# A change to a kernel

A Trainium2 kernel in Tile for eight cores. Each change is traced through the code before it is run; then its result is given, and at the end why.

## The inputs

From the reference program:

~~~python
kernel_name = 'mk_adaln_ffn_d2_seqx_r4_87d449'
~~~

The reference program's inputs, by name, type and shape, before any split over the cores:

~~~text
x: bfloat16 [64, 64, 1024]
cond_128: bfloat16 [64, 128]
fside_S_0: bfloat16 [64]
L0_cond_weight: bfloat16 [64, 16, 9]
L0_cond_c_weight: bfloat16 [64, 128]
L0_ffn_weight: bfloat16 [1024, 1024]
L1_cond_W0: bfloat16 [128, 128]
L1_cond_b0: bfloat16 [128]
L1_cond_W1: bfloat16 [128, 128]
L1_cond_b1: bfloat16 [128]
L1_cond_W2: bfloat16 [128, 8]
L1_cond_b2: bfloat16 [8]
L1_cond_weight: bfloat16 [8, 64, 64, 1]
L1_cond_bias_k: bfloat16 [8, 64]
L1_ffn_W: bfloat16 [1024, 1024]
L1_ffn_b: bfloat16 [1024]
L1_ffn_A: bfloat16 [1024, 32]
L1_ffn_Bmat: bfloat16 [32, 1024]
L1_ffn_LiMEs: bfloat16 [8, 32]
~~~

## The kernel

This version passes the check below. Parts that the changes do not touch are left out, as marked.

~~~python
import numpy as np
import ml_dtypes
from concourse import mybir, bass
from concourse.libnrt import get_dma_mask_from_physical, logical_to_physical_core_id, PhysicalAddress
ALL = ("core_a", "core_b", "hbm")
BF = mybir.dt.bfloat16
F16 = mybir.dt.float16
F32 = mybir.dt.float32
OP = mybir.AluOpType
AF = mybir.ActivationFunctionType
AX = mybir.AxisListType
ET = mybir.EngineType
G = [list(range(8))]
MAGIC = 1536.0
def input_shard_spec():
    return {
        "x": (ALL, None, None),
        "cond_128": (ALL, None),
        "L0_ffn_weight": (ALL, None),
        "L1_ffn_W": (None, ALL),
        "L1_ffn_A": (ALL, None),
    }
def consts():
    c = np.zeros((128, 128 + 128 + 2), np.float32)
    c[:, 0:128] = np.eye(128)
    for i in range(128):
        c[i | 1, 128 + i] = 1.0
    for o in range(128):
        c[o, 256 + (o // 16) % 2] = 1.0
    return c.astype(ml_dtypes.bfloat16)
def kernel(tc, ins, outs):
    nc = tc.nc
    out = outs[0]
    x = ins["x"]
    cnt = [0]
    pe, dve, act, pool, sp = nc.tensor, nc.vector, nc.scalar, nc.gpsimd, nc.sync
    with tc.sbuf_pool(name="sb", bufs=1) as P, tc.psum_pool(name="ps", bufs=8) as PS:
        def sb(shape, dt, name):
            return P.tile(shape, dt, name=name)
        def ps(shape, dt=F32):
            cnt[0] += 1
            n = 1
            for s in shape[1:]:
                n *= s
            full = PS.tile([128, 512 if dt == F32 else 1024], dt, name=f"bank{cnt[0]}", tag="bank")
            v = full[0:shape[0], 0:n]
            if len(shape) == 3:
                v = v.rearrange("p (a b) -> p a b", a=shape[1])
            elif len(shape) == 4:
                v = v.rearrange("p (a b c) -> p a b c", a=shape[1], b=shape[2])
            return v
        cst = sb([128, 258], BF, "cst")
        selT = sb([8, 512], BF, "selT")
        colsb = sb([128, 3], BF, "colsb")
        cols = sb([128, 3], F32, "cols")
        BB = sb([128, 1024], BF, "BB")
        LM = sb([128, 32], BF, "LM")
        LMT = sb([32, 8], BF, "LMT")
        xres = sb([128, 4, 1024], BF, "xres")
        identb = cst[:, 0:128]
        dup = cst[:, 128:256]
        gmask = cst[:, 256:258]
        identh = sb([128, 128], F16, "identh")
        identf = sb([128, 128], F32, "identf")
        zpT = sb([128, 512], BF, "zpT")
        ones8 = sb([128, 128], BF, "ones8")
        ones2 = sb([128, 128], F32, "ones2")
# ... lines 68 to 71 left out
        ag2 = sb([128, 512], BF, "ag2")
        cs2 = sb([128, 128], BF, "cs2")
# ... lines 74 to 77 left out
        wTs = sb([128, 512], BF, "wTs")
# ... lines 79 to 81 left out
        dg = sb([128, 2], F32, "dg")
        mine = sb([128, 2], F32, "mine")
        every = sb([128, 8, 2], F32, "every")
        g0 = sb([128, 8, 1024], BF, "g0")
        g1 = sb([128, 8, 1024], BF, "g1")
        g0v = g0[:].rearrange("p r (k o) -> p r k o", k=8)
        bank1 = {}
        def g1mm(t, q, ks=range(8)):
            if 0 in ks:
                bank1[t, q] = ps([128, 512])
            pg = bank1[t, q]
            for k in ks:
                pe.matmul(out=pg.rearrange("p (r o) -> p r o", r=4), lhsT=xqT[:, k, t * 128:(t + 1) * 128],
                          rhs=g0v[:, 4 * q:4 * q + 4, k, :], start=(k == 0), stop=(k == 7))
        def x1ev(t, q):
            dve.scalar_tensor_tensor(out=x1[:, t, q * 512:(q + 1) * 512], in0=bank1.pop((t, q)), scalar=asc[:, t:t + 1],
                                     in1=xres[:, t, q * 512:(q + 1) * 512], op0=OP.mult, op1=OP.add)
        def g1q(t, j, ks=range(8)):
            if 0 in ks:
                bank1[t, 'q', j] = ps([128, 256])
            for k in ks:
                pe.matmul(out=bank1[t, 'q', j].rearrange("p (r o) -> p r o", r=2), lhsT=xqT[:, k, t * 128:(t + 1) * 128],
                          rhs=g0v[:, 2 * j:2 * j + 2, k, :], start=(k == 0), stop=(k == 7))
        def x1evq(t, j):
            dve.scalar_tensor_tensor(out=x1[:, t, j * 256:(j + 1) * 256], in0=bank1.pop((t, 'q', j)), scalar=asc[:, t:t + 1],
                                     in1=xres[:, t, j * 256:(j + 1) * 256], op0=OP.mult, op1=OP.add)
        bankh = {}
        def hmm(t, q):
            p1 = bankh[t, q] = ps([128, 4, 128])
            for k in range(4):
                kk = 4 * q + k
                pe.matmul(out=p1[:, k], lhsT=x1[:, t, kk * 128:(kk + 1) * 128],
                          rhs=bd[:, t].rearrange("p h o -> p (h o)"), start=True, stop=True)
        def hev(t, q):
            tsl = slice(t * 128, (t + 1) * 128)
            dve.tensor_tensor(out=h1T[:, 4 * q:4 * q + 4, tsl], in0=bankh.pop((t, q)),
                              in1=aggb[:, tsl].unsqueeze(1).to_broadcast([128, 4, 128]), op=OP.add)
        bank2 = {}
        def g2mm(t, lo, hi, ks=range(8)):
            if 0 in ks:
                bank2[t, lo] = ps([128, hi - lo])
            for k in ks:
                pe.matmul(out=bank2[t, lo], lhsT=h1T[:, k, t * 128:(t + 1) * 128],
                          rhs=g1[:, k, lo:hi], start=(k == 0), stop=False)
        with tc.sbuf_pool(name="early", bufs=1) as E:
            def eb(shape, dt, name):
                return E.tile(shape, dt, name=name)
            w0 = eb([128, 1024], BF, "w0")
            wcv = eb([64, 16, 9], BF, "wcv")
            cwn = eb([64, 128], BF, "cwn")
            cond = eb([8, 128], BF, "cond")
            xs = eb([128, 4, 1032], BF, "xs")
            w1 = eb([128, 8, 128], BF, "w1")
            w8n = eb([8, 128], BF, "w8n")
            L0w = eb([128, 128], BF, "L0w")
            L1w = eb([128, 128], BF, "L1w")
            L2w = eb([128, 8], BF, "L2w")
            b2b = eb([8, 8], BF, "b2b")
            wkn = eb([128, 4, 2, 64], BF, "wkn")
            bk = eb([8, 64], BF, "bk")
            mp = eb([128, 8, 48], BF, "mp")
            mr = eb([128, 8, 48], BF, "mr")
            pv = eb([128, 2, 48], BF, "pv")
            m1f = eb([128, 48], F32, "m1f")
            warm = eb([128, 512], BF, "warm")
            tiny = eb([128, 1], F32, "tiny")
            gmf = eb([128, 2], F32, "gmf")
            wbd = eb([64, 9, 4, 2, 16], BF, "wbd")
            wmm = eb([128, 2], F32, "wmm")
            wsc = eb([128, 1], F32, "wsc")
            winv = eb([128, 1], F32, "winv")
            wq16 = eb([128, 1024], F16, "wq16")
            wdq = eb([128, 1024], BF, "wdq")
            wT0 = eb([128, 8, 128], BF, "wT0")
            wT1 = eb([128, 8, 128], BF, "wT1")
            gv = eb([128, 8, 96], BF, "gv")
            condT = eb([128, 8], BF, "condT")
            cwT = eb([128, 2, 64], BF, "cwT")
            AT = eb([32, 128], BF, "AT")
# ... lines 161 to 180 left out
            cdram = nc.inline_tensor(ca, name="cst_dram")
            xsrc = x.rearrange("(t h) (b c) l -> t c (h b) l", t=4, b=2)
            fs = ins["fside_S_0"][:].unsqueeze(1)
            wkv = ins["L1_cond_weight"].rearrange("k o i u -> (k o) (i u)").rearrange("(a p) i -> p a i", p=128)
            xrv = x.rearrange("n c l -> (n c) l").rearrange("(t p) l -> p t l", p=128)
            with tc.collective(replica_groups=G, shared_outs=[g0[:], mr[:], gv[:], g1[:], every[:]], sems=5) as cc, tc.manual_schedule():
                def bcast(dst, src, i):
                    return cc.remote_dma_broadcast_einops(dst, src, remote_sem=cc.sems[i], repeat="R p c -> S p R c")
                for hh in range(2):
                    sp.dma_start(out=w0[:, hh * 512:(hh + 1) * 512], in_=ins["L0_ffn_weight"][:, hh * 512:(hh + 1) * 512])
                act.dma_start(out=cst[:], in_=cdram[:, :])
                act.dma_start(out=wcv[:], in_=ins["L0_cond_weight"][:, :, :])
                dve.memset(LM[:], 0.0)
                dve.memset(tiny[:], 0.0)
                dve.memset(warm[:], 0.0)
                act.activation(out=tiny[:], in_=tiny[:], func=AF.Gelu)
                def ldx(eng, t, lo, hi):
                    eng.dma_start(out=xs[t * 32:(t + 1) * 32, :, 4 + lo:4 + hi], in_=xsrc[t, :, :, lo:hi])
                for t in (2, 3):
                    ldx(act, t, 0, 520)
                pwarm = ps([128, 512])
                for _ in range(76):
                    pe.matmul(out=pwarm[:, 0:64], lhsT=warm[:, 0:128], rhs=warm[:, 0:64], start=True, stop=True)
                pool.dma_start(out=cond[:], in_=ins["cond_128"][:, :])
                pool.dma_start(out=cwn[:], in_=ins["L0_cond_c_weight"][:, :])
                for t in (0, 1):
                    ldx(sp, t, 0, 520)
                sp.dma_start(out=L0w[:], in_=ins["L1_cond_W0"][:, :])
                for t in range(4):
                    ldx(sp, t, 520, 1024)
                for h in range(2):
                    pool.dma_start(out=colsb[h * 64:(h + 1) * 64, 0:1], in_=fs)
                pool.dma_start(out=colsb[:, 1:2], in_=ins["L1_cond_b0"][:].unsqueeze(1))
                pool.dma_start(out=colsb[:, 2:3], in_=ins["L1_cond_b1"][:].unsqueeze(1))
                pool.dma_start(out=wkn[:, :, 0, :], in_=wkv)
                pool.dma_start(out=w8n[:], in_=ins["L1_ffn_W"][0:8, :])
                pool.dma_start(out=pv[:, 1, 0:32], in_=ins["L1_ffn_A"][:, :])
                sp.dma_start(out=L1w[:], in_=ins["L1_cond_W1"][:, :])
                sp.dma_start(out=L2w[:], in_=ins["L1_cond_W2"][:, :])
                sp.dma_start(out=b2b[:], in_=ins["L1_cond_b2"][:].partition_broadcast(8))
                sp.dma_start(out=LM[0:8], in_=ins["L1_ffn_LiMEs"][:, :])
                sp.dma_start(out=bk[:], in_=ins["L1_cond_bias_k"][:, :])
                sp.dma_start(out=w1[:], in_=ins["L1_ffn_W"].rearrange("(a p) d -> p a d", p=128))
                dve.memset(xs[:, :, 0:4], 0.0)
                dve.memset(xs[:, :, 1028:1032], 0.0)
                dve.memset(bd[:], 0.0)
                dve.memset(ones8[:], 1.0)
                dve.memset(ones2[:], 1.0)
                for hh in range(2):
                    if hh:
                        dve.tensor_copy(out=gmf[:], in_=gmask)
                    dve.tensor_reduce(out=wmm[:, hh:hh + 1], in_=w0[:, hh * 512:(hh + 1) * 512], axis=AX.X, op=OP.max, apply_absolute_value=True)
                for g in range(2):
                    act.activation(out=wbd[:, :, :, g, :],
                                   in_=wcv[:].rearrange("o i t -> o t i").unsqueeze(2).to_broadcast([64, 9, 4, 16]),
                                   func=AF.Copy, scale=gmf[0:64, g:g + 1])
                dve.tensor_scalar(out=wsc[:], in0=wmm[:, 0:1], scalar1=wmm[:, 1:2], scalar2=1.0 / 127.0, op0=OP.max, op1=OP.mult)
                dve.reciprocal(out=winv[:], in_=wsc[:])
                dve.tensor_scalar(out=wq16[:], in0=w0[:], scalar1=winv[:], scalar2=MAGIC, op0=OP.mult, op1=OP.add)
                for hh in range(2):
                    hs = slice(hh * 512, (hh + 1) * 512)
                    dve.tensor_scalar(out=wdq[:, hs], in0=wq16[:, hs], scalar1=MAGIC, scalar2=wsc[:], op0=OP.subtract, op1=OP.mult)
                pcw = ps([128, 9, 64], BF)
                for t in range(9):
                    pe.transpose(out=pcw[:, t], in_=wbd[:, t].rearrange("o r g i -> o (r g i)"), identity=cst[0:64, 0:64])
                act.activation(out=wconv[:], in_=pcw, func=AF.Copy)
                pcd = ps([128, 136], BF)
                pe.transpose(out=pcd[:, 0:8], in_=cond[:], identity=cst[0:8, 0:8])
                pe.transpose(out=pcd[:, 8:72], in_=cwn[:], identity=cst[0:64, 0:64])
                pt = [ps([128, 4, 128], BF) for _ in range(2)]
                for k in range(4):
                    pe.transpose(out=pt[0][:, k], in_=wdq[:, k * 128:(k + 1) * 128], identity=identb)
                dve.tensor_copy(out=condT[:], in_=pcd[:, 0:8])
                dve.tensor_copy(out=cwT[:], in_=pcd[:, 8:72].unsqueeze(1).to_broadcast([128, 2, 64]))
                dve.tensor_copy(out=wT0[:, 0:4], in_=pt[0])
                for k in range(4):
                    pe.transpose(out=pt[1][:, k], in_=wdq[:, (4 + k) * 128:(5 + k) * 128], identity=identb)
                dve.tensor_copy(out=wT0[:, 4:8], in_=pt[1])
                i0 = bcast(g0[:], wT0[:].rearrange("p k o -> p (k o)"), 0)
                for lo, hi in ((32, 64), (64, 128)):
                    pool.memset(BB[lo:hi], 0.0)
                    pool.memset(zpT[lo:hi], 0.0)
                pool.memset(zpT[32:33], 1.0)
                pool.memset(cs2[:], 0.0)
                pool.memset(ag2[:], 1.0)
                pool.memset(y8[:], 0.0)
                pool.memset(dg[:], 0.0)
                pool.memset(wTs[:], 0.0)
                sp.dma_start(out=BB[32:33], in_=ins["L1_ffn_b"][:].unsqueeze(0))
                sp.dma_start(out=BB[0:32], in_=ins["L1_ffn_Bmat"][:, :])
                sp.dma_start(out=cs2[1:2, 32:40], in_=ins["L1_ffn_b"][0:8].unsqueeze(0))
                act.activation(out=cols[:], in_=colsb[:], func=AF.Copy)
                dve.tensor_copy(out=selT[:].rearrange("k (n o) -> k n o", n=8), in_=cst[0:8, 0:8].unsqueeze(2).to_broadcast([8, 8, 64]))
                dve.tensor_copy(out=wkn[:, :, 1], in_=wkn[:, :, 0])
                def f_ctx():
                    pctx = ps([128, 8])
                    pe.matmul(out=pctx, lhsT=cwT[:].rearrange("d h o -> d (h o)"), rhs=condT[:], start=True, stop=True)
                    for h in range(2):
                        sl = slice(h * 64, (h + 1) * 64)
                        dve.tensor_scalar(out=cb[sl], in0=pctx[sl].rearrange("p (t h) -> p t h", h=2)[:, :, h],
                                          scalar1=cols[sl, 0:1], scalar2=None, op0=OP.add)
                    dve.tensor_copy(out=identh[:], in_=identb)
                    dve.tensor_copy(out=identf[:], in_=identb)
                def f_mlp1():
                    ph = ps([128, 8])
                    pe.matmul(out=ph, lhsT=L0w[:], rhs=condT[:], start=True, stop=True)
                    act.activation(out=h1s[:], in_=ph, func=AF.Gelu, bias=cols[:, 1:2])
                def f_mlp2():
                    ph2 = ps([128, 8])
                    pe.matmul(out=ph2, lhsT=L1w[:], rhs=h1s[:], start=True, stop=True)
                    act.activation(out=h2s[:], in_=ph2, func=AF.Gelu, bias=cols[:, 2:3])
                def f_small():
                    psm = ps([128, 144], BF)
                    pe.transpose(out=psm[:, 0:8], in_=w8n[:], identity=cst[0:8, 0:8])
                    pe.transpose(out=psm[0:32, 8:16], in_=LM[0:8], identity=cst[0:8, 0:8])
                    pe.transpose(out=psm[0:32, 16:144], in_=pv[:, 1, 0:32], identity=identb)
                    dve.tensor_copy(out=LMT[:], in_=psm[0:32, 8:16])
                    dve.tensor_copy(out=AT[:], in_=psm[0:32, 16:144])
                    dve.tensor_copy(out=pv[:, 1, 32:40], in_=psm[:, 0:8])
                def f_ali():
                    pal = ps([128, 8])
                    pe.matmul(out=pal, lhsT=AT[:], rhs=LMT[:], start=True, stop=True)
                    dve.tensor_copy(out=pv[:, 1, 40:48], in_=pal)
                def f_logits():
                    pl = ps([8, 8])
                    pe.matmul(out=pl, lhsT=h2s[:], rhs=L2w[:], start=True, stop=True)
                    dve.tensor_tensor(out=lg[:], in0=pl, in1=b2b[:], op=OP.add)
                    dve.tensor_reduce(out=lm[:], in_=lg[:], axis=AX.X, op=OP.max, negate=True)
                def f_soft():
                    act.activation(out=le[:], in_=lg[:], func=AF.Exp, bias=lm[:])
                def f_soft2():
                    dve.tensor_reduce(out=ls[:], in_=le[:], axis=AX.X, op=OP.add)
                    dve.reciprocal(out=ls[:], in_=ls[:])
                    dve.tensor_scalar(out=att[:], in0=le[:], scalar1=ls[:], scalar2=None, op0=OP.mult)
                def f_m1():
                    pm1 = ps([128, 8, 48])
                    for k in range(8):
                        pe.matmul(out=pm1[:, k], lhsT=wdq[:, k * 128:(k + 1) * 128], rhs=pv[:, 1], start=True, stop=True)
                    bankm.append(pm1)
                bankm = []
                def mev():
                    act.activation(out=mp[:], in_=bankm[0], func=AF.Copy)
                def f_wk():
                    pwk = ps([128, 4, 128], BF)
                    for a in range(4):
                        pe.transpose(out=pwk[:, a], in_=wkn[:, a].rearrange("p h i -> p (h i)"), identity=identb)
                    act.activation(out=wkT[:].rearrange("p k o -> p (k o)"), in_=pwk.rearrange("p a b -> p (a b)"), func=AF.Copy)
                def f_att():
                    pat = ps([8, 8], BF)
                    pe.transpose(out=pat, in_=att[:], identity=cst[0:8, 0:8])
                    pab = ps([128, 4, 8])
                    for t in range(4):
                        pe.matmul(out=pab[:, t], lhsT=selT[:, t * 128:(t + 1) * 128], rhs=att[:], start=True, stop=True)
                    dve.tensor_copy(out=attbc[:], in_=pab)
                    dve.tensor_copy(out=attT[:], in_=pat)
                banka = []
                def f_agg():
                    pabb = ps([128, 512])
                    for n in range(8):
                        pe.matmul(out=pabb[:, n * 64:(n + 1) * 64], lhsT=attT[:, n:n + 1].to_broadcast([8, 128]), rhs=bk[:], start=True, stop=True)
                    banka.append(pabb)
                def aggev():
                    act.activation(out=ag2[0:1], in_=banka[0][0:1], func=AF.Copy)
                    act.activation(out=aggb[:], in_=banka[0], func=AF.Copy)
                bankx = {}
                def xtr(s):
                    px = bankx[s] = ps([128, 8, 128], BF)
                    for k in range(8):
                        pe.transpose(out=px[:, k], in_=xs[:, s, 4 + k * 128:4 + (k + 1) * 128], identity=identb)
                def evt(s):
                    act.activation(out=xT[:, :, :, s, :], in_=bankx[s].rearrange("p k (t c) -> p k t c", t=4), func=AF.Copy)
                def conv(pc, q, tap, ts):
                    for t in ts:
                        for s in range(4):
                            b = s % 2
                            pe.matmul(out=pc[t][s * 32:(s + 1) * 32],
                                      lhsT=wconv[t * 32:(t + 1) * 32, tap, b * 32:(b + 1) * 32],
                                      rhs=xs[t * 32:(t + 1) * 32, s, q * 512 + tap:q * 512 + tap + 512],
                                      start=(tap == 0), stop=(tap == 8), tile_position=(t * 32, s * 32))
                def yev(pc, t, q):
                    act.activation(out=y[:, t, q * 512:(q + 1) * 512], in_=pc[t], func=AF.Identity, bias=cb[:, t:t + 1])
                def yevd(pc, t, q):
                    dve.tensor_scalar(out=y[:, t, q * 512:(q + 1) * 512], in0=pc[t], scalar1=cb[:, t:t + 1], scalar2=None, op0=OP.add)
                def red(t, q):
                    dve.tensor_reduce(out=am[:, t, q:q + 1], in_=y[:, t, q * 512:(q + 1) * 512], axis=AX.X, op=OP.max, apply_absolute_value=True)
                def scl(t):
                    dve.tensor_scalar(out=asc[:, t:t + 1], in0=am[:, t, 0:1], scalar1=am[:, t, 1:2], scalar2=1.0 / 127.0, op0=OP.max, op1=OP.mult)
                def rcp(t):
                    dve.reciprocal(out=ainv[:, t:t + 1], in_=asc[:, t:t + 1])
                def qnt(t, eng=dve):
                    if eng is act:
                        act.activation(out=q16[:, t], in_=y[:, t], func=AF.Copy, scale=ainv[:, t:t + 1], bias=MAGIC)
                        return
                    dve.tensor_scalar(out=q16[:, t], in0=y[:, t], scalar1=ainv[:, t:t + 1], scalar2=MAGIC, op0=OP.mult, op1=OP.add)
                bankq = {}
                def qtr(t):
                    px = bankq[t] = ps([128, 8, 128], F16)
                    for k in range(8):
                        pe.transpose(out=px[:, k], in_=q16[:, t, k * 128:(k + 1) * 128], identity=identh[:])
                def qev(t, eng, ks=slice(0, 8)):
                    o = xqT[:, ks, t * 128:(t + 1) * 128]
                    if eng is dve:
                        dve.tensor_scalar(out=o, in0=bankq[t][:, ks], scalar1=-MAGIC, scalar2=None, op0=OP.add)
                    else:
                        act.activation(out=o, in_=bankq[t], func=AF.Copy, bias=-MAGIC)
                fills = {6: (f_mlp2, f_wk)}
                f_ctx()
                f_mlp1()
                pc0 = [ps([128, 512]) for _ in range(4)]
                for tap in range(9):
                    conv(pc0, 0, tap, range(4))
                    for f in fills.get(tap, ()):
                        f()
                f_small()
                f_logits()
                xtr(0)
                f_ali()
                yev(pc0, 0, 0)
                yevd(pc0, 1, 0)
                yev(pc0, 2, 0)
                yev(pc0, 3, 0)
                red(0, 0)
                f_soft()
                red(1, 0)
                f_soft2()
                evt(0)
                pc1 = [ps([128, 512]) for _ in range(4)]
                for tap in range(9):
                    conv(pc1, 1, tap, range(4))
                red(2, 0)
                f_att()
                f_m1()
                pool.tensor_tensor(out=tmp[:], in0=wkT[:].unsqueeze(1).to_broadcast([128, 4, 8, 64]),
                                   in1=attbc[:].unsqueeze(3).to_broadcast([128, 4, 8, 64]), op=OP.mult)
                yev(pc1, 0, 1)
                yev(pc1, 1, 1)
                mev()
                yev(pc1, 2, 1)
                yev(pc1, 3, 1)
                pool.dma_start(out=xres[:, 0:2], in_=xrv[:, 0:2])
                i1 = cc.remote_dma_broadcast_einops(mr[:], mp[:], remote_sem=cc.sems[1], rearrange="R P S F -> S P R F")
                cc.wait_inc(cc.sems[1], i1, acquire=[mr[:]])
                xtr(1)
                evt(1)
                red(0, 1)
                scl(0)
                rcp(0)
                qnt(0)
                red(1, 1)
                xtr(2)
                evt(2)
                f_agg()
                xtr(3)
                qtr(0)
                pt1 = ps([128, 8, 128], BF)
                for a in range(8):
                    pe.transpose(out=pt1[:, a], in_=w1[:, a], identity=identb)
                qev(0, dve, slice(0, 4))
                qev(0, dve, slice(4, 8))
                scl(1)
                rcp(1)
                qnt(1, act)
                evt(3)
                act.activation(out=wT1[:], in_=pt1, func=AF.Copy)
                dve.tensor_reduce(out=m1f[:], in_=mr[:].rearrange("p r c -> p c r"), axis=AX.X, op=OP.add)
                dve.tensor_copy(out=pv[:, 0], in_=m1f[:])
                pool.tensor_tensor(out=tmp[:, :, 0:4], in0=tmp[:, :, 0:4], in1=tmp[:, :, 4:8], op=OP.add)
                i4 = bcast(gv[:], pv[:].rearrange("p a b -> p (a b)"), 4)
                cc.wait_inc(cc.sems[4], i4, acquire=[gv[:]])
                pool.tensor_tensor(out=tmp[:, :, 0:2], in0=tmp[:, :, 0:2], in1=tmp[:, :, 2:4], op=OP.add)
                for h in range(2):
                    sl = slice(h * 64, (h + 1) * 64)
                    pool.tensor_tensor(out=bd[sl, :, h, :], in0=tmp[sl, :, 0], in1=tmp[sl, :, 1], op=OP.add)
                red(2, 1)
                scl(2)
                rcp(2)
                qnt(2)
                red(3, 0)
                red(3, 1)
                scl(3)
                rcp(3)
                qnt(3)
                i2 = bcast(g1[:], wT1[:].rearrange("p k o -> p (k o)"), 2)
                pool.dma_start(out=xres[:, 2:4], in_=xrv[:, 2:4])
                cc.wait_inc(cc.sems[0], i0, acquire=[g0[:]])
                cc.wait_inc(cc.sems[2], i2, acquire=[g1[:]])
                g1mm(0, 0)
                qtr(1)
                qev(1, act)
                aggev()
                g1mm(0, 1, range(0, 4))
                qtr(2)
                qev(2, dve)
                x1ev(0, 0)
                pcs = ps([128, 48])
                for k in range(8):
                    pe.matmul(out=pcs, lhsT=ones8[:], rhs=gv[:, k, 48:96], start=(k == 0), stop=(k == 7))
                act.activation(out=cs2[0:1, 0:48], in_=pcs[0:1], func=AF.Copy)
                pzx = ps([128, 4, 48])
                for t in range(4):
# ... lines 481 to 487 left out
                def zq(t):
                    for k in range(8):
                        pe.matmul(out=pzq[t // 2][:, t % 2], lhsT=xqT[:, k, t * 128:(t + 1) * 128], rhs=gv[:, k, 0:48], start=(k == 0), stop=(k == 7))
                def y8f(t):
                    dve.scalar_tensor_tensor(out=y8[:, t, 0:48], in0=pzq[t // 2][:, t % 2], scalar=asc[:, t:t + 1], in1=y8s[:, t], op0=OP.mult, op1=OP.add)
                pzt = ps([128, 512])
                pn = ps([128, 4, 16])
                def bias():
                    for t in range(4):
                        pe.matmul(out=pn[:, t], lhsT=ag2[:, t * 128:(t + 1) * 128], rhs=cs2[:, 32:48], start=(t == 0), stop=False)
                    pe.matmul(out=pzt, lhsT=cs2[:], rhs=ag2[:], start=True, stop=False)
                def zmixn(t):
                    pe.matmul(out=pn[:, t], lhsT=bd[:, t].rearrange("p h o -> p (h o)"), rhs=y8[:, t, 32:48], start=False, stop=(t == 3))
                def zmixt(t):
                    pe.matmul(out=pzt[:, t * 128:(t + 1) * 128], lhsT=y8[:, t], rhs=bd[:, t].rearrange("p h o -> p (h o)"), start=False, stop=(t == 3))
# ... lines 503 to 525 left out
                i3 = bcast(every[:], mine[:], 3)
                cc.wait_inc(cc.sems[3], i3, acquire=[every[:]])
                x1ev(0, 1)
                g1mm(1, 0, range(7, 8))
# ... lines 530 to 539 left out
        with tc.sbuf_pool(name="late", bufs=1) as E:
            def eb(shape, dt, name):
                return E.tile(shape, dt, name=name)
# ... lines 543 to 551 left out
            def b48(ap):
                return ap.to_broadcast([128, 4, 8])
            def finish(t, lo, hi):
                pg = bank2.pop((t, lo))
                pe.matmul(out=pg, lhsT=zpT[:, t * 128:(t + 1) * 128], rhs=BB[:, lo:hi], start=False, stop=True)
                dve.tensor_tensor(out=o[:, t, lo:hi], in0=pg, in1=x1[:, t, lo:hi], op=OP.add)
            def sA():
                dve.tensor_reduce(out=sc[:], in_=every[:].rearrange("p r s -> p s r"), axis=AX.X, op=OP.max)
                dve.tensor_scalar(out=sc[:], in0=sc[:], scalar1=1e-6, scalar2=2.0, op0=OP.max, op1=OP.mult)
                dve.reciprocal(out=sc[:], in_=sc[:])
                dve.tensor_scalar(out=d[:], in0=hd[:, :, 1], scalar1=sc[:, 1:2], scalar2=None, op0=OP.mult)
                dve.scalar_tensor_tensor(out=l[:, :, 0:8], in0=hd[:, :, 0], scalar=sc[:, 0:1], in1=d[:], op0=OP.mult, op1=OP.add)
                for t in range(4):
                    dve.max(out=top[:, t], in_=l[:, t, 0:8])
                dve.tensor_tensor(out=l[:, :, 0:8], in0=l[:, :, 0:8], in1=b48(top[:, :, 0:1]), op=OP.subtract)
                dve.tensor_tensor(out=l[:, :, 8:9], in0=top[:, :, 1:2], in1=top[:, :, 0:1], op=OP.subtract)
                act.activation(out=l[:], in_=l[:], func=AF.Exp)
            def sB():
                dve.tensor_reduce(out=rs[:], in_=l[:, :, 0:8], axis=AX.X, op=OP.add)
                dve.tensor_tensor(out=d[:], in0=l[:, :, 0:8], in1=b48(l[:, :, 8:9]), op=OP.subtract)
                dve.reciprocal(out=rs[:], in_=rs[:])
                dve.tensor_tensor(out=d[:], in0=d[:], in1=b48(rs[:].unsqueeze(2)), op=OP.mult)
                act.activation(out=d[:], in_=d[:], func=AF.Exp, scale=-2.0)
                dve.tensor_tensor(out=p[:], in0=l[:, :, 0:8], in1=b48(rs[:].unsqueeze(2)), op=OP.mult)
            def sC():
                dve.tensor_scalar(out=d[:], in0=d[:], scalar1=1.0, scalar2=None, op0=OP.add)
                dve.reciprocal(out=d[:], in_=d[:])
                dve.tensor_tensor(out=p[:], in0=p[:], in1=d[:], op=OP.mult)
                dve.tensor_reduce(out=rs[:], in_=p[:], axis=AX.X, op=OP.add)
                dve.tensor_scalar(out=rs[:], in0=rs[:], scalar1=1e-9, scalar2=None, op0=OP.add)
                dve.reciprocal(out=rs[:], in_=rs[:])
                dve.tensor_tensor(out=wgt[:], in0=p[:], in1=b48(rs[:].unsqueeze(2)), op=OP.mult)
            def sD(a, b):
                pw = ps([8, (b - a) * 128])
                for t in range(a, b):
                    pe.matmul(out=pw[:, (t - a) * 128:(t - a + 1) * 128], lhsT=wgt[:, t], rhs=dup, start=True, stop=True)
                act.activation(out=wTs[0:8, a * 128:b * 128], in_=pw, func=AF.Copy)
            def sE(a, b):
                pp = ps([32, (b - a) * 128])
                pe.matmul(out=pp, lhsT=LM[:], rhs=wTs[:, a * 128:b * 128], start=True, stop=True)
                dve.scalar_tensor_tensor(out=zpT[0:32, a * 128:b * 128], in0=pp, scalar=0.5, in1=zT[:, a * 128:b * 128], op0=OP.mult, op1=OP.mult)
# ... lines 593 to 658 left out
            with tc.collective(replica_groups=G, shared_outs=[gat[:]], sems=19) as cc:
                for arm in tc.SwitchCoreId(engines=[ET.Pool, ET.SP], n=128):
                    rank = arm.logical % 8
                    base = arm.logical - rank
                    if rank == 0:
                        cc.wait_entry_barrier(synchronizes=[gat[:]])
                        for i, (t, lo, hi, groups) in enumerate(pieces):
                            sp.dma_start(out=outv[0, t, :, lo:hi], in_=o[:, t, lo:hi])
                            for j, grp in enumerate(groups):
                                inc = 0
                                for r in grp:
                                    phr = logical_to_physical_core_id(base + r, 0, trn_type="TRN2")
                                    inc += bin(get_dma_mask_from_physical(phr, arm.pa.phys)).count("1")
                                cc.wait_inc(cc.sems[first[i] + j], inc, acquire=[gat[:, grp[0] - 1:grp[-1], t, lo:hi]])
                                sp.dma_start(out=outv[grp[0]:grp[-1] + 1, t, :, lo:hi].rearrange("r p l -> p r l"),
                                             in_=gat[:, grp[0] - 1:grp[-1], t, lo:hi])
# ... lines 675 to 682 left out
~~~

## The check

Each version is built for the chip and then run in the instruction-level simulator with its race detector on. The run must end, and the outputs must be finite and agree with the reference within bounds. A version can fail by a data race, a semaphore race, a deadlock, NaN or inf, wrong values, a read of memory that it has not written, or a refusal by the build. The simulator fills memory that was never written with NaN and refuses most reads of bytes that still belong to an earlier tile. Tile gives a tile its slot at its first write; tiles of one tag take their slots in the order in which the code first writes them, while other ready work may be reordered; a deadlock over slots is found when the kernel is built.

## Change 1, to the kernel above

~~~diff
--- before.py
+++ after.py
@@ -146,7 +146,6 @@
             warm = eb([128, 512], BF, "warm")
             tiny = eb([128, 1], F32, "tiny")
             gmf = eb([128, 2], F32, "gmf")
-            wbd = eb([64, 9, 4, 2, 16], BF, "wbd")
             wmm = eb([128, 2], F32, "wmm")
             wsc = eb([128, 1], F32, "wsc")
             winv = eb([128, 1], F32, "winv")
@@ -186,26 +185,23 @@
             with tc.collective(replica_groups=G, shared_outs=[g0[:], mr[:], gv[:], g1[:], every[:]], sems=5) as cc, tc.manual_schedule():
                 def bcast(dst, src, i):
                     return cc.remote_dma_broadcast_einops(dst, src, remote_sem=cc.sems[i], repeat="R p c -> S p R c")
-                for hh in range(2):
-                    sp.dma_start(out=w0[:, hh * 512:(hh + 1) * 512], in_=ins["L0_ffn_weight"][:, hh * 512:(hh + 1) * 512])
+                def ldx(eng, t, lo, hi):
+                    eng.dma_start(out=xs[t * 32:(t + 1) * 32, :, 4 + lo:4 + hi], in_=xsrc[t, :, :, lo:hi])
+                act.dma_start(out=wcv[:], in_=ins["L0_cond_weight"][:, :, :])
+                ldx(sp, 0, 0, 520)
                 act.dma_start(out=cst[:], in_=cdram[:, :])
-                act.dma_start(out=wcv[:], in_=ins["L0_cond_weight"][:, :, :])
-                dve.memset(LM[:], 0.0)
+                ldx(sp, 2, 0, 520)
+                ldx(act, 1, 0, 520)
+                ldx(sp, 3, 0, 520)
                 dve.memset(tiny[:], 0.0)
                 dve.memset(warm[:], 0.0)
+                dve.memset(LM[:], 0.0)
                 act.activation(out=tiny[:], in_=tiny[:], func=AF.Gelu)
-                def ldx(eng, t, lo, hi):
-                    eng.dma_start(out=xs[t * 32:(t + 1) * 32, :, 4 + lo:4 + hi], in_=xsrc[t, :, :, lo:hi])
-                for t in (2, 3):
-                    ldx(act, t, 0, 520)
-                pwarm = ps([128, 512])
-                for _ in range(76):
-                    pe.matmul(out=pwarm[:, 0:64], lhsT=warm[:, 0:128], rhs=warm[:, 0:64], start=True, stop=True)
-                pool.dma_start(out=cond[:], in_=ins["cond_128"][:, :])
-                pool.dma_start(out=cwn[:], in_=ins["L0_cond_c_weight"][:, :])
-                for t in (0, 1):
-                    ldx(sp, t, 0, 520)
-                sp.dma_start(out=L0w[:], in_=ins["L1_cond_W0"][:, :])
+                for hh in range(2):
+                    pool.dma_start(out=w0[:, hh * 512:(hh + 1) * 512], in_=ins["L0_ffn_weight"][:, hh * 512:(hh + 1) * 512])
+                pool.dma_start(out=L0w[:], in_=ins["L1_cond_W0"][:, :])
+                sp.dma_start(out=cond[:], in_=ins["cond_128"][:, :])
+                sp.dma_start(out=cwn[:], in_=ins["L0_cond_c_weight"][:, :])
                 for t in range(4):
                     ldx(sp, t, 520, 1024)
                 for h in range(2):
@@ -226,83 +222,78 @@
                 dve.memset(bd[:], 0.0)
                 dve.memset(ones8[:], 1.0)
                 dve.memset(ones2[:], 1.0)
+                dve.tensor_copy(out=gmf[:], in_=gmask)
+                dve.tensor_copy(out=identh[:], in_=identb)
+                dve.tensor_copy(out=identf[:], in_=identb)
+                pcd = ps([128, 136], BF)
+                pcw = ps([128, 9, 64], BF)
+                pm = ps([128, 512])
+                def warmup(n):
+                    for _ in range(n):
+                        pe.matmul(out=pm[:, 64:128], lhsT=warm[:, 0:128], rhs=warm[:, 0:64], start=True, stop=True)
+                warmup(42)
+                for t in range(9):
+                    pe.transpose(out=pcw[:, t], in_=wcv[:, :, t].unsqueeze(1).to_broadcast([64, 8, 16]), identity=cst[0:64, 0:64])
+                wcg = wconv[:].rearrange("p t (b g j) -> p (t b) g j", b=2, g=2)
+                pcg = pcw.rearrange("p t (b g j) -> p (t b) g j", b=2, g=2)
+                act.activation(out=wcg[:, :, 0], in_=pcg[:, :, 0], func=AF.Copy, scale=gmf[:, 0:1])
+                dve.tensor_scalar(out=wcg[:, :, 1], in0=pcg[:, :, 1], scalar1=gmf[:, 1:2], scalar2=None, op0=OP.mult)
+                warmup(24)
+                pe.transpose(out=pcd[:, 0:8], in_=cond[:], identity=cst[0:8, 0:8])
+                pe.transpose(out=pcd[:, 8:72], in_=cwn[:], identity=cst[0:64, 0:64])
+                act.activation(out=condT[:], in_=pcd[:, 0:8], func=AF.Copy)
+                act.activation(out=cwT[:], in_=pcd[:, 8:72].unsqueeze(1).to_broadcast([128, 2, 64]), func=AF.Copy)
                 for hh in range(2):
-                    if hh:
-                        dve.tensor_copy(out=gmf[:], in_=gmask)
                     dve.tensor_reduce(out=wmm[:, hh:hh + 1], in_=w0[:, hh * 512:(hh + 1) * 512], axis=AX.X, op=OP.max, apply_absolute_value=True)
-                for g in range(2):
-                    act.activation(out=wbd[:, :, :, g, :],
-                                   in_=wcv[:].rearrange("o i t -> o t i").unsqueeze(2).to_broadcast([64, 9, 4, 16]),
-                                   func=AF.Copy, scale=gmf[0:64, g:g + 1])
                 dve.tensor_scalar(out=wsc[:], in0=wmm[:, 0:1], scalar1=wmm[:, 1:2], scalar2=1.0 / 127.0, op0=OP.max, op1=OP.mult)
                 dve.reciprocal(out=winv[:], in_=wsc[:])
                 dve.tensor_scalar(out=wq16[:], in0=w0[:], scalar1=winv[:], scalar2=MAGIC, op0=OP.mult, op1=OP.add)
                 for hh in range(2):
                     hs = slice(hh * 512, (hh + 1) * 512)
                     dve.tensor_scalar(out=wdq[:, hs], in0=wq16[:, hs], scalar1=MAGIC, scalar2=wsc[:], op0=OP.subtract, op1=OP.mult)
-                pcw = ps([128, 9, 64], BF)
-                for t in range(9):
-                    pe.transpose(out=pcw[:, t], in_=wbd[:, t].rearrange("o r g i -> o (r g i)"), identity=cst[0:64, 0:64])
-                act.activation(out=wconv[:], in_=pcw, func=AF.Copy)
-                pcd = ps([128, 136], BF)
-                pe.transpose(out=pcd[:, 0:8], in_=cond[:], identity=cst[0:8, 0:8])
-                pe.transpose(out=pcd[:, 8:72], in_=cwn[:], identity=cst[0:64, 0:64])
-                pt = [ps([128, 4, 128], BF) for _ in range(2)]
-                for k in range(4):
-                    pe.transpose(out=pt[0][:, k], in_=wdq[:, k * 128:(k + 1) * 128], identity=identb)
-                dve.tensor_copy(out=condT[:], in_=pcd[:, 0:8])
-                dve.tensor_copy(out=cwT[:], in_=pcd[:, 8:72].unsqueeze(1).to_broadcast([128, 2, 64]))
-                dve.tensor_copy(out=wT0[:, 0:4], in_=pt[0])
-                for k in range(4):
-                    pe.transpose(out=pt[1][:, k], in_=wdq[:, (4 + k) * 128:(5 + k) * 128], identity=identb)
-                dve.tensor_copy(out=wT0[:, 4:8], in_=pt[1])
-                i0 = bcast(g0[:], wT0[:].rearrange("p k o -> p (k o)"), 0)
-                for lo, hi in ((32, 64), (64, 128)):
-                    pool.memset(BB[lo:hi], 0.0)
-                    pool.memset(zpT[lo:hi], 0.0)
-                pool.memset(zpT[32:33], 1.0)
-                pool.memset(cs2[:], 0.0)
-                pool.memset(ag2[:], 1.0)
-                pool.memset(y8[:], 0.0)
-                pool.memset(dg[:], 0.0)
-                pool.memset(wTs[:], 0.0)
+                def f_w0t():
+                    pt = ps([128, 8, 128], BF)
+                    for k in range(8):
+                        pe.transpose(out=pt[:, k], in_=wdq[:, k * 128:(k + 1) * 128], identity=identb)
+                    dve.tensor_copy(out=wT0[:, 0:4], in_=pt[:, 0:4])
+                    act.activation(out=wT0[:, 4:8], in_=pt[:, 4:8], func=AF.Copy)
+                pool.memset(BB[32:64], 0.0)
+                pool.memset(BB[64:128], 0.0)
                 sp.dma_start(out=BB[32:33], in_=ins["L1_ffn_b"][:].unsqueeze(0))
                 sp.dma_start(out=BB[0:32], in_=ins["L1_ffn_Bmat"][:, :])
-                sp.dma_start(out=cs2[1:2, 32:40], in_=ins["L1_ffn_b"][0:8].unsqueeze(0))
-                act.activation(out=cols[:], in_=colsb[:], func=AF.Copy)
-                dve.tensor_copy(out=selT[:].rearrange("k (n o) -> k n o", n=8), in_=cst[0:8, 0:8].unsqueeze(2).to_broadcast([8, 8, 64]))
-                dve.tensor_copy(out=wkn[:, :, 1], in_=wkn[:, :, 0])
                 def f_ctx():
-                    pctx = ps([128, 8])
-                    pe.matmul(out=pctx, lhsT=cwT[:].rearrange("d h o -> d (h o)"), rhs=condT[:], start=True, stop=True)
+                    pe.matmul(out=pm[:, 0:8], lhsT=cwT[:].rearrange("d h o -> d (h o)"), rhs=condT[:], start=True, stop=True)
+                    pe.matmul(out=pm[:, 8:16], lhsT=L0w[:], rhs=condT[:], start=True, stop=True)
+                    act.activation(out=cols[:], in_=colsb[:], func=AF.Copy)
                     for h in range(2):
                         sl = slice(h * 64, (h + 1) * 64)
-                        dve.tensor_scalar(out=cb[sl], in0=pctx[sl].rearrange("p (t h) -> p t h", h=2)[:, :, h],
-                                          scalar1=cols[sl, 0:1], scalar2=None, op0=OP.add)
-                    dve.tensor_copy(out=identh[:], in_=identb)
-                    dve.tensor_copy(out=identf[:], in_=identb)
-                def f_mlp1():
-                    ph = ps([128, 8])
-                    pe.matmul(out=ph, lhsT=L0w[:], rhs=condT[:], start=True, stop=True)
-                    act.activation(out=h1s[:], in_=ph, func=AF.Gelu, bias=cols[:, 1:2])
+                        act.activation(out=cb[sl], in_=pm[sl, 0:8].rearrange("p (t h) -> p t h", h=2)[:, :, h],
+                                       func=AF.Identity, bias=cols[sl, 0:1])
+                    act.activation(out=h1s[:], in_=pm[:, 8:16], func=AF.Gelu, bias=cols[:, 1:2])
+                pm2 = []
                 def f_mlp2():
-                    ph2 = ps([128, 8])
+                    pm2.append(ps([128, 512]))
+                    ph2 = pm2[0][:, 0:8]
                     pe.matmul(out=ph2, lhsT=L1w[:], rhs=h1s[:], start=True, stop=True)
                     act.activation(out=h2s[:], in_=ph2, func=AF.Gelu, bias=cols[:, 2:3])
                 def f_small():
-                    psm = ps([128, 144], BF)
+                    pwk = ps([128, 656], BF)
+                    for a in range(4):
+                        pe.transpose(out=pwk[:, a * 128:(a + 1) * 128], in_=wkn[:, a].rearrange("p h i -> p (h i)"), identity=identb)
+                    psm = pwk[:, 512:656]
                     pe.transpose(out=psm[:, 0:8], in_=w8n[:], identity=cst[0:8, 0:8])
                     pe.transpose(out=psm[0:32, 8:16], in_=LM[0:8], identity=cst[0:8, 0:8])
                     pe.transpose(out=psm[0:32, 16:144], in_=pv[:, 1, 0:32], identity=identb)
                     dve.tensor_copy(out=LMT[:], in_=psm[0:32, 8:16])
                     dve.tensor_copy(out=AT[:], in_=psm[0:32, 16:144])
                     dve.tensor_copy(out=pv[:, 1, 32:40], in_=psm[:, 0:8])
+                    return lambda: dve.tensor_copy(out=wkT[:].rearrange("p k o -> p (k o)"), in_=pwk[:, 0:512])
                 def f_ali():
-                    pal = ps([128, 8])
+                    pal = pm2[0][:, 8:16]
                     pe.matmul(out=pal, lhsT=AT[:], rhs=LMT[:], start=True, stop=True)
                     dve.tensor_copy(out=pv[:, 1, 40:48], in_=pal)
                 def f_logits():
-                    pl = ps([8, 8])
+                    pl = pm2[0][0:8, 16:24]
                     pe.matmul(out=pl, lhsT=h2s[:], rhs=L2w[:], start=True, stop=True)
                     dve.tensor_tensor(out=lg[:], in0=pl, in1=b2b[:], op=OP.add)
                     dve.tensor_reduce(out=lm[:], in_=lg[:], axis=AX.X, op=OP.max, negate=True)
@@ -320,19 +311,13 @@
                 bankm = []
                 def mev():
                     act.activation(out=mp[:], in_=bankm[0], func=AF.Copy)
-                def f_wk():
-                    pwk = ps([128, 4, 128], BF)
-                    for a in range(4):
-                        pe.transpose(out=pwk[:, a], in_=wkn[:, a].rearrange("p h i -> p (h i)"), identity=identb)
-                    act.activation(out=wkT[:].rearrange("p k o -> p (k o)"), in_=pwk.rearrange("p a b -> p (a b)"), func=AF.Copy)
                 def f_att():
-                    pat = ps([8, 8], BF)
-                    pe.transpose(out=pat, in_=att[:], identity=cst[0:8, 0:8])
-                    pab = ps([128, 4, 8])
+                    pab = ps([128, 512])
                     for t in range(4):
-                        pe.matmul(out=pab[:, t], lhsT=selT[:, t * 128:(t + 1) * 128], rhs=att[:], start=True, stop=True)
-                    dve.tensor_copy(out=attbc[:], in_=pab)
-                    dve.tensor_copy(out=attT[:], in_=pat)
+                        pe.matmul(out=pab[:, t * 8:(t + 1) * 8], lhsT=selT[:, t * 128:(t + 1) * 128], rhs=att[:], start=True, stop=True)
+                    pe.matmul(out=pab[0:8, 32:40], lhsT=att[:], rhs=cst[0:8, 0:8], start=True, stop=True)
+                    dve.tensor_copy(out=attbc[:], in_=pab[:, 0:32].rearrange("p (t k) -> p t k", t=4))
+                    dve.tensor_copy(out=attT[:], in_=pab[0:8, 32:40])
                 banka = []
                 def f_agg():
                     pabb = ps([128, 512])
@@ -383,65 +368,74 @@
                         dve.tensor_scalar(out=o, in0=bankq[t][:, ks], scalar1=-MAGIC, scalar2=None, op0=OP.add)
                     else:
                         act.activation(out=o, in_=bankq[t], func=AF.Copy, bias=-MAGIC)
-                fills = {6: (f_mlp2, f_wk)}
                 f_ctx()
-                f_mlp1()
                 pc0 = [ps([128, 512]) for _ in range(4)]
                 for tap in range(9):
                     conv(pc0, 0, tap, range(4))
-                    for f in fills.get(tap, ()):
-                        f()
-                f_small()
-                f_logits()
-                xtr(0)
-                f_ali()
                 yev(pc0, 0, 0)
+                f_w0t()
+                i0 = bcast(g0[:], wT0[:].rearrange("p k o -> p (k o)"), 0)
+                pool.memset(zpT[32:64], 0.0)
+                pool.memset(zpT[64:128], 0.0)
+                pool.memset(zpT[32:33], 1.0)
+                pool.memset(cs2[:], 0.0)
+                pool.memset(ag2[:], 1.0)
+                pool.memset(y8[:], 0.0)
+                pool.memset(dg[:], 0.0)
+                pool.memset(wTs[:], 0.0)
+                sp.dma_start(out=cs2[1:2, 32:40], in_=ins["L1_ffn_b"][0:8].unsqueeze(0))
+                pc1 = [ps([128, 512]) for _ in range(4)]
+                for tap in range(9):
+                    conv(pc1, 1, tap, range(4))
                 yevd(pc0, 1, 0)
                 yev(pc0, 2, 0)
                 yev(pc0, 3, 0)
+                dve.tensor_copy(out=selT[:].rearrange("k (n o) -> k n o", n=8), in_=cst[0:8, 0:8].unsqueeze(2).to_broadcast([8, 8, 64]))
+                dve.tensor_copy(out=wkn[:, :, 1], in_=wkn[:, :, 0])
                 red(0, 0)
+                red(1, 0)
+                yev(pc1, 0, 1)
+                yevd(pc1, 1, 1)
+                f_mlp2()
+                wkev = f_small()
+                xtr(0)
+                f_logits()
+                f_ali()
                 f_soft()
-                red(1, 0)
+                wkev()
+                red(0, 1)
+                scl(0)
+                rcp(0)
                 f_soft2()
-                evt(0)
-                pc1 = [ps([128, 512]) for _ in range(4)]
-                for tap in range(9):
-                    conv(pc1, 1, tap, range(4))
-                red(2, 0)
+                qnt(0)
+                yev(pc1, 2, 1)
+                yev(pc1, 3, 1)
+                f_m1()
+                xtr(1)
                 f_att()
-                f_m1()
                 pool.tensor_tensor(out=tmp[:], in0=wkT[:].unsqueeze(1).to_broadcast([128, 4, 8, 64]),
                                    in1=attbc[:].unsqueeze(3).to_broadcast([128, 4, 8, 64]), op=OP.mult)
-                yev(pc1, 0, 1)
-                yev(pc1, 1, 1)
                 mev()
-                yev(pc1, 2, 1)
-                yev(pc1, 3, 1)
                 pool.dma_start(out=xres[:, 0:2], in_=xrv[:, 0:2])
                 i1 = cc.remote_dma_broadcast_einops(mr[:], mp[:], remote_sem=cc.sems[1], rearrange="R P S F -> S P R F")
                 cc.wait_inc(cc.sems[1], i1, acquire=[mr[:]])
-                xtr(1)
-                evt(1)
-                red(0, 1)
-                scl(0)
-                rcp(0)
-                qnt(0)
+                evt(0)
                 red(1, 1)
+                scl(1)
+                rcp(1)
                 xtr(2)
-                evt(2)
-                f_agg()
+                qtr(0)
+                qev(0, dve, slice(0, 4))
+                qev(0, dve, slice(4, 8))
                 xtr(3)
-                qtr(0)
                 pt1 = ps([128, 8, 128], BF)
                 for a in range(8):
                     pe.transpose(out=pt1[:, a], in_=w1[:, a], identity=identb)
-                qev(0, dve, slice(0, 4))
-                qev(0, dve, slice(4, 8))
-                scl(1)
-                rcp(1)
                 qnt(1, act)
-                evt(3)
-                act.activation(out=wT1[:], in_=pt1, func=AF.Copy)
+                evt(1)
+                evt(2)
+                red(2, 0)
+                red(3, 0)
                 dve.tensor_reduce(out=m1f[:], in_=mr[:].rearrange("p r c -> p c r"), axis=AX.X, op=OP.add)
                 dve.tensor_copy(out=pv[:, 0], in_=m1f[:])
                 pool.tensor_tensor(out=tmp[:, :, 0:4], in0=tmp[:, :, 0:4], in1=tmp[:, :, 4:8], op=OP.add)
@@ -455,18 +449,20 @@
                 scl(2)
                 rcp(2)
                 qnt(2)
-                red(3, 0)
                 red(3, 1)
                 scl(3)
                 rcp(3)
                 qnt(3)
+                cc.wait_inc(cc.sems[0], i0, acquire=[g0[:]])
+                g1mm(0, 0)
+                f_agg()
+                qtr(1)
+                qev(1, act)
+                evt(3)
+                act.activation(out=wT1[:], in_=pt1, func=AF.Copy)
                 i2 = bcast(g1[:], wT1[:].rearrange("p k o -> p (k o)"), 2)
                 pool.dma_start(out=xres[:, 2:4], in_=xrv[:, 2:4])
-                cc.wait_inc(cc.sems[0], i0, acquire=[g0[:]])
                 cc.wait_inc(cc.sems[2], i2, acquire=[g1[:]])
-                g1mm(0, 0)
-                qtr(1)
-                qev(1, act)
                 aggev()
                 g1mm(0, 1, range(0, 4))
                 qtr(2)
~~~

### Trace

1. Hunks in order.
 - `wbd` (SBUF, 2304 B a partition) is removed.
 - Loads are reordered over SP, ACT and Pool: `wcv`, `cst`, `xs`, `w0`, `L0w`, `cond`, `cwn`. `pwarm` is removed.
 - `pcd`, `pcw`, `pm` are requested up front; `warmup` writes `pm[:, 64:128]`. The convolution weights are transposed straight from `wcv` with a stride-0 axis and masked on evacuation by ACT and DVE.
 - `condT`, `cwT` move to ACT; `f_w0t` uses one bank instead of two. Pool memsets are split around i0.
 - `f_ctx` absorbs `f_mlp1` in `pm`; `pm2` carries three small results; `pwk` and `psm` share a bank; `f_att` uses one bank with a matmul in place of a transpose.
 - The main sequence is reordered; the sems[0] wait moves before the i2 broadcast.

2. Load coverage. `ldx` for columns 0:520 now has t=0 (SP), 2 (SP), 1 (ACT), 3 (SP); the loop for 520:1024 is kept. All four 32-partition groups are covered. `memset(LM)` still precedes `sp.dma_start(out=LM[0:8]...)`. `tiny` and `warm` are set before use. `gmf` needs only `cst` and is copied before the masks read it. Every consumer keeps a writer.

3. New transpose: `in_=wcv[:, :, t].unsqueeze(1).to_broadcast([64, 8, 16])`. The source is [64,16] with step 9, so the operand is 64 partitions with free pattern [0,8],[9,16], 128 columns. Output `pcw[:, t]` is [128,64]; identity is [64,64]. Shapes agree: 128 output partitions, 64 columns. Is it legal? The Trainium skill's SBUF page describes an operand as a start address with step and count pairs in up to four dimensions, so dim 0 on partitions and two free dims fit. The passing kernel has a stride-0 stationary operand in `attT[:, n:n + 1].to_broadcast([8, 128])`, but every stationary operand it prints is two-dimensional, so a builder shape check on three dimensions cannot be excluded. No printed line refuses it. This remains the residual risk.

4. Do the values match? Before, `wbd` gave partition r*32+g*16+i the value w[o,i,tap]*mask(o,g). Now partition p holds w[o,p%16,tap]; `"p t (b g j) -> p (t b) g j"` splits o into b*32+g*16+j. The t step is 64 = 2*32, so (t b) merges to 18. The half g=0 is scaled by `gmf[:, 0:1]`, which is 1 where (p//16)%2==0; g=1 by column 1. First trip p=0: o in 0..15 and 32..47 kept. p=16: o in 16..31 and 48..63 kept. Last, p=127: (127//16)%2=1, so the odd groups are kept. Before, p=127 had g=1 and kept the same o. Values are equal. The scale now uses 128 partitions and `gmf` has 128.

5. Transpose write pairs: 64 output columns at offsets t*128 B, unit step, even count. The 2-byte pair rule on the PSUM page therefore puts each element at its own place. `pcd` counts are 8 and 64; `psm` starts at element 512, byte 1024, with counts 8, 8 and 128. All are even and aligned. `pwk` takes 656*2=1312 B, `pt` 2048 B: one bank each.

6. Bank collision: ACT reads `pcg[:, :, 0]` while DVE reads `pcg[:, :, 1]`, the same bank and quadrants. Likewise `pt[:, 0:4]` on DVE and `pt[:, 4:8]` on ACT. Both pairs lie in one tile, and Tile serialises any same-bank pair of two engines within a tensor, so these run one after the other. Their SBUF outputs, interleaved 16-element runs of `wconv` and halves of `wT0`, share no byte.

7. Accumulate bits. In `pm` the groups at 64:128, 0:8 and 8:16 each begin and end in one matmul. In `pm2`, 0:8, 8:16 and 16:24 likewise; `pab` likewise. `start` clears bits and leaves data, and no open sum is in these banks, so earlier results survive until read.

8. Slot count, by first write: pm, pcw, pcd, pc0[0..3], pt = 8. Before pt, `yev(pc0, 0, 0)` is already written. pc1 needs four: pm (last read in `f_ctx`), pcw, pcd and pc0[0] all have last readers earlier in the code; pt is a fifth. Live then: pc0[1..3] plus pc1 = 7. Next pm2, pwk, px0 come after the reads of pc0[1..3]. Live: pc1[2], pc1[3], pm2, pwk, px0 = 5. Middle: px0, pm1, px1, pab = 4. Later px1, px2, px3, pt1 = 4, as both `qev(0, dve, ...)` reads of q0 precede px3. Then bank1(0,0), pabb, q1 with px3 and pt1 = 5, as `evt(1)` and `evt(2)` precede. Even with strict rotation: pc1[3] takes pc0[0]'s slot, pm2 pc0[1]'s, pm1 pt's, px3 pm2's, pt1 pwk's (after `wkev()`), bank1(0,0) px0's, pabb pm1's, q1 px1's; each last reader is earlier. No cycle.

9. `f_ctx`: `cols` is copied on ACT before its readers. ACT Identity with `bias=cols[sl, 0:1]` and input `pm[sl, 0:8]` keeps partitions 0 and 64 aligned and gives the same sum as the DVE form. `h1s` uses the same product, in columns 8:16.

10. `f_small` and `f_att`. `wkn[:, :, 1]` is copied before `f_small`; `w8n`, `LM`, `pv[:, 1, 0:32]` are loaded earlier. `f_ali` follows `f_small`, and `f_m1` follows both, so all 48 columns of `pv[:, 1]` are written. `wkev()` precedes the Pool multiply reading `wkT`. `pab[0:8, 32:40]` = att.T @ I, the transpose; `att` must already be BF, because it was transposed into a BF tile, and products with 1.0 keep it. `selT` is written before `f_att`.

11. Quantisation chain: `red(0,0)`, `red(0,1)`, `scl(0)`, `rcp(0)`, `qnt(0)` are in order, with y(0,1) from `yev(pc1, 0, 1)`. For t=1: red(1,0), `yevd(pc1, 1, 1)`, red(1,1), scl, rcp, `qnt(1, act)`, then `qtr(1)`. For t=2: red(2,0), the unchanged red(2,1), scl(2). For t=3: red(3,0) moved earlier, red(3,1), scl(3). Nothing reads an unwritten `am` or `asc`. `identh` is copied near the top, before `qtr(0)`.

12. Pool memsets: `BB[32:64]` is cleared before the DMA into `BB[32:33]`; `zpT[32:33]` is set after the zero; `cs2` is cleared before its DMA; `ag2` is set before `aggev`. Each order is the tracked program order.

13. Could the semaphores cross? Broadcast order stays i0, i1, i4, i2; waits stay 1, 4, 0, 2. Each has its own `cc.sems`, so no increment can meet another wait. The wait on sems[0] now precedes i2, but it needs only peers' i0, issued before any core's first wait. No core needs i2 to pass it. The `wT0` source depends on DVE and ACT copies traced before i0. `f_agg` runs after `f_att` and before `aggev`; `evt(3)` and the `wT1` copy follow `xtr(3)` and the `pt1` transposes and precede i2.

14. Weighing: no ordering, slot, value or initialisation fault was found. The riskiest new access is the three-dimensional broadcast operand of the weight transpose; the 4-D operand layout admits it, and the (b g j) mask reproduces `wbd`. A builder refusal there is the main alternative. Forecast: the version will pass.

Verdict before the run: it passes the check (chance of passing: 79 in 100).

### Result

The version was refused by the build.

~~~text
AssertionError: matmul: the stationary operand (lhsT) lowers to [[144, 64], [0, 8], [9, 16]], which must be a [K, M] pattern with exactly one free dimension (got 3 dims including the partition dim); slice or rearrange lhsT so its free dims merge (the compiler back end: "RHS AP can only have one free dimension")
~~~

## Trying a fix

The refused operand is `wcv[:, :, t].unsqueeze(1).to_broadcast([64, 8, 16])` in the weight transposes. One row of `wcv` holds 16*9 = 144 elements over 64 partitions; the broadcast adds [0, 8] and the slice leaves [9, 16]. A step-0 axis cannot merge with a step-9 axis, so two free dimensions remain, and a stationary operand may have one. Step 3 named this risk but argued from the general operand layout. The change set it off by dropping `wbd`, whose (r g i) axes were contiguous. A repair must supply 128 contiguous columns per tap. One unmasked copy of `wcv` into a contiguous tile does so, and the masks stay on the evacuation. The other printed stationary operands have one free dimension or merge to one.

~~~diff
--- before.py
+++ after.py
@@ -147,4 +147,5 @@
             tiny = eb([128, 1], F32, "tiny")
             gmf = eb([128, 2], F32, "gmf")
+            wrep = eb([64, 9, 8, 16], BF, "wrep")
             wmm = eb([128, 2], F32, "wmm")
             wsc = eb([128, 1], F32, "wsc")
@@ -226,4 +227,5 @@
                 dve.tensor_copy(out=identh[:], in_=identb)
                 dve.tensor_copy(out=identf[:], in_=identb)
+                act.activation(out=wrep[:], in_=wcv[:].rearrange("o i t -> o t i").unsqueeze(2).to_broadcast([64, 9, 8, 16]), func=AF.Copy)
                 pcd = ps([128, 136], BF)
                 pcw = ps([128, 9, 64], BF)
@@ -234,5 +236,5 @@
                 warmup(42)
                 for t in range(9):
-                    pe.transpose(out=pcw[:, t], in_=wcv[:, :, t].unsqueeze(1).to_broadcast([64, 8, 16]), identity=cst[0:64, 0:64])
+                    pe.transpose(out=pcw[:, t], in_=wrep[:, t].rearrange("o r i -> o (r i)"), identity=cst[0:64, 0:64])
                 wcg = wconv[:].rearrange("p t (b g j) -> p (t b) g j", b=2, g=2)
                 pcg = pcw.rearrange("p t (b g j) -> p (t b) g j", b=2, g=2)
~~~

`wrep[:, t]` merges to one free dimension of 128, and partition p of the transpose still receives w[o, p%16, tap], so the masks remain right. The tile takes 9*8*16*2 = 2304 bytes a partition, exactly what `wbd` took in the passing kernel, and no PSUM slot is added. The ACT copy waits only for the `wcv` load. The remaining risk is a later fault that the build refusal hid, in the reordered broadcasts or shared banks; the slot count shows none. Chance of passing: 82 in 100.

The patched version passed the check.

The run confirms that one free dimension clears the refusal and that the masks on evacuation give right values; the patched version was not run on a chip. The patch cures the fault for the check. It gives up the direct transpose from `wcv`: one ACT copy and 2304 bytes return.

"must supply 128 contiguous columns per tap" is too strong: the columns need one free dimension, which need not be contiguous, as the step-0 `attT` operand shows. "waits only for the `wcv` load" is false too: the copy stands behind the `tiny` Gelu in ACT's order.

## Why change 1 failed

The deciding rule comes from the builder's message: `in_` of a transpose becomes the stationary operand, which must be a [K, M] pattern with exactly one free dimension. Two free dimensions, each of more than one element, merge only where the outer step equals the inner count times the inner step. Before the change, `wbd[:, t].rearrange("o r g i -> o (r g i)")` protected these lines: its axes lay side by side in memory. All nine taps have the refused form.

On a chip. The build refuses this version, so no program exists and nothing reaches a chip.

The trace in hindsight. Step 3 went wrong. It formed the right pattern, then asked whether the operand encoding could hold it. It noted that every printed stationary operand is two-dimensional and that a builder shape check could not be excluded, yet it went on with "No printed line refuses it", so the absence of a rule decided the step. Step 14 repeats the error with "the 4-D operand layout admits it": the encoding's dimensions do not settle what the build accepts as a stationary operand.

The printed code pointed the other way: the old transpose flattens with `"o r g i -> o (r g i)"`, and the calls that use `cwT`, `bd` and `wkn` as stationary operands flatten likewise, while three-dimensional patterns stand on `rhs`, as in `g0v[:, 4 * q:4 * q + 4, k, :]`. An attempt to merge [0, 8] with [9, 16] shows that it fails.

The refused build tested none of the other steps. The patched version keeps the mask on evacuation of step 4 and the PSUM slots of step 8, and its pass bears out both conclusions.

To carry over. When a change feeds a broadcast or strided view straight to a transpose's `in_` or a matmul's `lhsT`, write out its step and count pairs and check that the free dimensions merge into one; a stride-0 outer dimension over an inner one of nonzero step does not, where both have more than one element.
